# Pacing of the level-2 patch reloads on the sync queue

A Trainium2 kernel in raw Bass, reviewed for correctness before it was run.

## The reference

~~~python
import numpy as np
import jax
import jax.numpy as jnp
def _softmax(x, axis=-1):
    return jax.nn.softmax(x, axis=axis)
def _gelu(x):
    return jax.nn.gelu(x, approximate=True)
def _silu(x):
    return jax.nn.silu(x)
def _sigmoid(x):
    return jax.nn.sigmoid(x)
def _layernorm(x, axis=-1, eps=1e-05):
    m = jnp.mean(x, axis=axis, keepdims=True)
    v = jnp.var(x, axis=axis, keepdims=True)
    return (x - m) / jnp.sqrt(v + eps)
def _scatter_add(tgt, idx, src, axis=0):
    return tgt.at[idx].add(src)
def _segment_sum(src, seg, n):
    return jax.ops.segment_sum(src, seg, n)
kernel_name = 'mk_vit_tower_d1_tok_img768_r4_a4e7ed'
def setup_inputs(seed: int=0):
    np.random.seed(seed)
    _w = jnp.asarray
    def _rec_inputs():
        import jax
        import jax.numpy as jnp
        _rk = jax.random.key(seed)
        x = -0.000596345 + 1.00056 * jax.random.normal(jax.random.fold_in(_rk, 1), (16, 3, 64, 64), jnp.float32)
        return x
    x = _rec_inputs()
    def _L0_tok_setup():
        import jax, jax.numpy as jnp
        import numpy as np
        B = 16
        IMG = 64
        CH = 3
        EMBED = 64
        GP = 16
        PRE = [1, 2, 4]
        N_LEVELS = 3
        FUSED = EMBED * N_LEVELS
        def hilbert_flat_indices(n):
            t = np.arange(n * n, dtype=np.int64)
            x = np.zeros(n * n, dtype=np.int64)
            y = np.zeros(n * n, dtype=np.int64)
            s = 1
            while s < n:
                rx = 1 & t // 2
                ry = 1 & (t ^ rx)
                swap = ry == 0
                flip = swap & (rx == 1)
                x = np.where(flip, s - 1 - x, x)
                y = np.where(flip, s - 1 - y, y)
                x2 = np.where(swap, y, x)
                y2 = np.where(swap, x, y)
                x, y = (x2, y2)
                x = x + s * rx
                y = y + s * ry
                t = t // 4
                s *= 2
            return y * n + x
        def _level(x, idx, W, b, p, gp):
            Bsz, C, H, _ = x.shape
            h = H // p
            t = x.reshape(Bsz, C, h, p, h, p).transpose(0, 2, 4, 3, 5, 1).reshape(Bsz, h * h, p * p * C)
            t = t[:, idx]
            t = t.reshape(Bsz, h * h // gp, gp * p * p * C)
            return t @ W.T + b
        def _interp_linear(x, n_out):
            L = x.shape[1]
            pos = (jnp.arange(n_out, dtype=jnp.float32) + 0.5) * (L / n_out) - 0.5
            pos = jnp.clip(pos, 0.0, L - 1)
            i0 = jnp.floor(pos).astype(jnp.int32)
            i1 = jnp.minimum(i0 + 1, L - 1)
            w = (pos - i0).astype(x.dtype)
            return x[:, i0] * (1.0 - w)[None, :, None] + x[:, i1] * w[None, :, None]
        key = jax.random.key(seed)
        ks = jax.random.split(key, 9)
        inp = {'x': jax.random.normal(ks[0], (B, CH, IMG, IMG), jnp.float32)}
        for i, p in enumerate(PRE):
            din = CH * p * p * GP
            inp[f'W{i}'] = jax.random.normal(ks[1 + 2 * i], (EMBED, din), jnp.float32) * din ** (-0.5)
            inp[f'b{i}'] = jax.random.normal(ks[2 + 2 * i], (EMBED,), jnp.float32) * 0.02
        inp['Wf'] = jax.random.normal(ks[7], (FUSED, FUSED), jnp.float32) * FUSED ** (-0.5)
        inp['bf'] = jax.random.normal(ks[8], (FUSED,), jnp.float32) * 0.02
        for i, p in enumerate(PRE):
            inp[f'idx{i}'] = jnp.asarray(hilbert_flat_indices(IMG // p), jnp.int32)
        return inp
    _L0_tok_all = _L0_tok_setup()
    _L0_tok_in = {k: v for k, v in _L0_tok_all.items() if k in ('W0', 'b0', 'W1', 'b1', 'W2', 'b2', 'Wf', 'bf', 'idx0', 'idx1', 'idx2')}
    del _L0_tok_all
    def _L0_attn_setup():
        import jax, jax.numpy as jnp
        import numpy as np
        EMBED = 192
        HEADS = 12
        HEAD_DIM = EMBED // HEADS
        LN_EPS = 1e-05
        key = jax.random.key(seed)
        k1, k2, k3 = jax.random.split(key, 3)
        B, T = (2, 1024)
        x = jax.random.normal(k1, (B, T, EMBED), dtype=jnp.float32)
        w_qkv = jax.random.normal(k2, (EMBED, 3 * EMBED), dtype=jnp.float32) * EMBED ** (-0.5)
        w_out = jax.random.normal(k3, (EMBED, EMBED), dtype=jnp.float32) * EMBED ** (-0.5)
        b_out = jnp.zeros((EMBED,), dtype=jnp.float32)
        ln_g = jnp.ones((EMBED,), dtype=jnp.float32)
        ln_b = jnp.zeros((EMBED,), dtype=jnp.float32)
        return {'x': x, 'w_qkv': w_qkv, 'w_out': w_out, 'b_out': b_out, 'ln_g': ln_g, 'ln_b': ln_b}
    _L0_attn_all = _L0_attn_setup()
    _L0_attn_in = {k: v for k, v in _L0_attn_all.items() if k in ('w_qkv', 'w_out', 'b_out', 'ln_g', 'ln_b')}
    del _L0_attn_all
    def _L0_ffn_setup():
        import jax, jax.numpy as jnp
        import numpy as np
        D_MODEL = 192
        N_EXPERTS = 16
        TOP_K = 2
        D_FF = 4 * D_MODEL
        B, L = (4, 512)
        key = jax.random.key(seed)
        ks = jax.random.split(key, 6)
        s_in = 1.0 / np.sqrt(D_MODEL)
        s_ff = 1.0 / np.sqrt(D_FF)
        x = jax.random.normal(ks[0], (B, L, D_MODEL), dtype=jnp.float32)
        Wr = jax.random.uniform(ks[1], (N_EXPERTS, D_MODEL), jnp.float32, -s_in, s_in)
        W1 = jax.random.uniform(ks[2], (N_EXPERTS, D_MODEL, D_FF), jnp.float32, -s_in, s_in)
        b1 = jax.random.uniform(ks[3], (N_EXPERTS, D_FF), jnp.float32, -s_in, s_in)
        W2 = jax.random.uniform(ks[4], (N_EXPERTS, D_FF, D_MODEL), jnp.float32, -s_ff, s_ff)
        b2 = jax.random.uniform(ks[5], (N_EXPERTS, D_MODEL), jnp.float32, -s_ff, s_ff)
        return {'x': x, 'Wr': Wr, 'W1': W1, 'b1': b1, 'W2': W2, 'b2': b2}
    _L0_ffn_all = _L0_ffn_setup()
    _L0_ffn_in = {k: v for k, v in _L0_ffn_all.items() if k in ('Wr', 'W1', 'b1', 'W2', 'b2')}
    del _L0_ffn_all
    return {'x': x, 'L0_tok_W0': _L0_tok_in['W0'], 'L0_tok_b0': _L0_tok_in['b0'], 'L0_tok_W1': _L0_tok_in['W1'], 'L0_tok_b1': _L0_tok_in['b1'], 'L0_tok_W2': _L0_tok_in['W2'], 'L0_tok_b2': _L0_tok_in['b2'], 'L0_tok_Wf': _L0_tok_in['Wf'], 'L0_tok_bf': _L0_tok_in['bf'], 'L0_tok_idx0': _L0_tok_in['idx0'], 'L0_tok_idx1': _L0_tok_in['idx1'], 'L0_tok_idx2': _L0_tok_in['idx2'], 'L0_attn_w_qkv': _L0_attn_in['w_qkv'], 'L0_attn_w_out': _L0_attn_in['w_out'], 'L0_attn_b_out': _L0_attn_in['b_out'], 'L0_attn_ln_g': _L0_attn_in['ln_g'], 'L0_attn_ln_b': _L0_attn_in['ln_b'], 'L0_ffn_Wr': _L0_ffn_in['Wr'], 'L0_ffn_W1': _L0_ffn_in['W1'], 'L0_ffn_b1': _L0_ffn_in['b1'], 'L0_ffn_W2': _L0_ffn_in['W2'], 'L0_ffn_b2': _L0_ffn_in['b2']}
def reference(x, L0_tok_W0, L0_tok_b0, L0_tok_W1, L0_tok_b1, L0_tok_W2, L0_tok_b2, L0_tok_Wf, L0_tok_bf, L0_tok_idx0, L0_tok_idx1, L0_tok_idx2, L0_attn_w_qkv, L0_attn_w_out, L0_attn_b_out, L0_attn_ln_g, L0_attn_ln_b, L0_ffn_Wr, L0_ffn_W1, L0_ffn_b1, L0_ffn_W2, L0_ffn_b2):
    import jax
    import jax.numpy as jnp
    def _L0_tok_ref(x, W0, b0, W1, b1, W2, b2, Wf, bf, idx0, idx1, idx2):
        import jax, jax.numpy as jnp
        import numpy as np
        B = 16
        IMG = 64
        CH = 3
        EMBED = 64
        GP = 16
        PRE = [1, 2, 4]
        N_LEVELS = 3
        FUSED = EMBED * N_LEVELS
        def hilbert_flat_indices(n):
            t = np.arange(n * n, dtype=np.int64)
            x = np.zeros(n * n, dtype=np.int64)
            y = np.zeros(n * n, dtype=np.int64)
            s = 1
            while s < n:
                rx = 1 & t // 2
                ry = 1 & (t ^ rx)
                swap = ry == 0
                flip = swap & (rx == 1)
                x = np.where(flip, s - 1 - x, x)
                y = np.where(flip, s - 1 - y, y)
                x2 = np.where(swap, y, x)
                y2 = np.where(swap, x, y)
                x, y = (x2, y2)
                x = x + s * rx
                y = y + s * ry
                t = t // 4
                s *= 2
            return y * n + x
        def _level(x, idx, W, b, p, gp):
            Bsz, C, H, _ = x.shape
            h = H // p
            t = x.reshape(Bsz, C, h, p, h, p).transpose(0, 2, 4, 3, 5, 1).reshape(Bsz, h * h, p * p * C)
            t = t[:, idx]
            t = t.reshape(Bsz, h * h // gp, gp * p * p * C)
            return t @ W.T + b
        def _interp_linear(x, n_out):
            L = x.shape[1]
            pos = (jnp.arange(n_out, dtype=jnp.float32) + 0.5) * (L / n_out) - 0.5
            pos = jnp.clip(pos, 0.0, L - 1)
            i0 = jnp.floor(pos).astype(jnp.int32)
            i1 = jnp.minimum(i0 + 1, L - 1)
            w = (pos - i0).astype(x.dtype)
            return x[:, i0] * (1.0 - w)[None, :, None] + x[:, i1] * w[None, :, None]
        Ws = [(idx0, W0, b0, PRE[0]), (idx1, W1, b1, PRE[1]), (idx2, W2, b2, PRE[2])]
        outs = [_level(x, idx, W, b, p, GP) for idx, W, b, p in Ws]
        n_tokens = outs[0].shape[1]
        outs = [outs[0]] + [_interp_linear(o, n_tokens) for o in outs[1:]]
        y = jnp.concatenate(outs, axis=-1)
        return y @ Wf.T + bf
    def _L0_attn_ref(x, w_qkv, w_out, b_out, ln_g, ln_b):
        import jax, jax.numpy as jnp
        import numpy as np
        EMBED = 192
        HEADS = 12
        HEAD_DIM = EMBED // HEADS
        LN_EPS = 1e-05
        B, T, E = x.shape
        qkv = jnp.einsum('bte,ef->btf', x, w_qkv)
        q, k, v = jnp.split(qkv, 3, axis=-1)
        def split_heads(t):
            return t.reshape(B, T, HEADS, HEAD_DIM).transpose(0, 2, 1, 3)
        q, k, v = map(split_heads, (q, k, v))
        scores = jnp.einsum('bhtd,bhsd->bhts', q, k) / jnp.sqrt(jnp.float32(HEAD_DIM))
        attn = jax.nn.softmax(scores, axis=-1)
        out = jnp.einsum('bhts,bhsd->bhtd', attn, v)
        out = out.transpose(0, 2, 1, 3).reshape(B, T, E)
        y = jnp.einsum('bte,ef->btf', out, w_out) + b_out
        mu = jnp.mean(y, axis=-1, keepdims=True)
        var = jnp.var(y, axis=-1, keepdims=True)
        y = (y - mu) * jax.lax.rsqrt(var + LN_EPS) * ln_g + ln_b
        return y
    def _L0_ffn_ref(x, Wr, W1, b1, W2, b2):
        import jax, jax.numpy as jnp
        import numpy as np
        D_MODEL = 192
        N_EXPERTS = 16
        TOP_K = 2
        D_FF = 4 * D_MODEL
        B, L = (4, 512)
        logits = jnp.einsum('bld,ed->ble', x, Wr)
        probs = jax.nn.softmax(logits, axis=-1)
        top_p, top_idx = jax.lax.top_k(probs, TOP_K)
        gating = jnp.sum(jax.nn.one_hot(top_idx, N_EXPERTS, dtype=probs.dtype) * top_p[..., None], axis=-2)
        gate_e = jnp.moveaxis(gating, -1, 0)
        def step(y, params):
            W1e, b1e, W2e, b2e, ge = params
            h = jax.nn.gelu(jnp.einsum('bld,df->blf', x, W1e) + b1e, approximate=False)
            out = jnp.einsum('blf,fd->bld', h, W2e) + b2e
            return (y + ge[..., None] * out, None)
        y0 = jnp.zeros_like(x)
        y, _ = jax.lax.scan(step, y0, (W1, b1, W2, b2, gate_e))
        return x + y
    h = _L0_tok_ref(x, L0_tok_W0, L0_tok_b0, L0_tok_W1, L0_tok_b1, L0_tok_W2, L0_tok_b2, L0_tok_Wf, L0_tok_bf, L0_tok_idx0, L0_tok_idx1, L0_tok_idx2)
    h = h + _L0_attn_ref(_layernorm(h, axis=-1), L0_attn_w_qkv, L0_attn_w_out, L0_attn_b_out, L0_attn_ln_g, L0_attn_ln_b)
    h = h + _L0_ffn_ref(_layernorm(h, axis=-1), L0_ffn_Wr, L0_ffn_W1, L0_ffn_b1, L0_ffn_W2, L0_ffn_b2)
    return h
_drawn_inputs = setup_inputs
def setup_inputs(seed=0):
    import zlib
    import numpy as np
    out = dict(_drawn_inputs(seed))
    spreads = {'L0_attn_b_out': (0.0, 0.1), 'L0_attn_ln_g': (1.0, 0.2), 'L0_attn_ln_b': (0.0, 0.1)}
    factors = {'L0_ffn_Wr': 3.468,
     'L0_ffn_W1': 3.513,
     'L0_ffn_b1': 8.0,
     'L0_ffn_W2': 3.254,
     'L0_ffn_b2': 8.0}
    for name, (base, spread) in spreads.items():
        noise = np.random.default_rng([zlib.crc32(name.encode()), seed]).standard_normal(out[name].shape)
        drawn = base * np.exp(spread * noise) if base else spread * noise
        out[name] = jnp.asarray(drawn.astype(out[name].dtype))
    for name, factor in factors.items():
        out[name] = (out[name] * factor).astype(out[name].dtype)
    return out
~~~

## The kernel before

This version passed the check below.

Parts that the change does not touch are left out, as marked.

~~~python
import concourse.bass as bass
from concourse import mybir
from contextlib import ExitStack
def vit_tower(nc, x0, x1, x2, w0t, w1t, w2t, b012, wft, bf, idx0, idx1, idx2, w_qkv, w_out, b_out, ln_g, ln_b,
              wrt, ew1, eb1, ew2, eb2, c_ident, c_tri, c_interp1, c_interp2, c_iota, out):
    fp32, bf16, i32, u32 = mybir.dt.float32, mybir.dt.bfloat16, mybir.dt.int32, mybir.dt.uint32
    ALU, ACT, AX = mybir.AluOpType, mybir.ActivationFunctionType, mybir.AxisListType
    ds = bass.ds
    P = 128
    B, T, E = out.shape
    TT = T // P
    NT = B * TT
    GP = 16
    C0, C1, C2 = (a.shape[1] // B for a in (x0, x1, x2))
    T1, T2 = idx1.shape[0] // GP, idx2.shape[0] // GP
    EM = w0t.shape[1]
    KH = E // 2
    HD, HEADS = 16, E // 16
    U, HU = 4, HEADS // 4
    HH = HEADS // 2
    G, GU = HEADS // 4, 4
    TURN, READY = (1, 0, 3, 2), (2, 4, 4)
    NPART = 3
    QPART, KPART = (0, 1, 2, 0, 1, 0), (0, 0, 0, 1, 1, 2)
    KS = len(QPART) * HD
    KM = KS + NPART
    X0, X1, X2 = GP * C0, GP * C1, GP * C2
    QC = 2 * E // P
    STAGE = (slice(0, 2), slice(2, QC))
    RUNS = {0: ((0, 0, P), (1, 0, E - P), (1, E - P, P)), 1: ((2, 0, P),)}
# ... lines 31 to 33 left out
    NE, _, FF = ew1.shape
    FC = FF // P
    TOPK = 2
    PAIRS = TOPK * NT
    NTILE = PAIRS + NE - 1
    SEG = P + NT * P
    RW, PR = E + 16, 16
    OFF = 2 * NT * P + P + 2 * P * PR
    EPS = 1e-5
    SCALE = 1.0 / HD ** 0.5
    slot_d = nc.dram_tensor("slot_rows", (NE * SEG + P * PR, RW), fp32).ap()
    g1_d = nc.dram_tensor("level1_patches", (idx1.shape[0], x1.shape[1]), fp32).ap()
    g2_d = nc.dram_tensor("level2_patches", (idx2.shape[0], x2.shape[1]), fp32).ap()
    o2_d = nc.dram_tensor("level2_rows", (B * T2, E), fp32).ap()
    qk_d = nc.dram_tensor("qk_parts", (2, 2, NPART, E, T), bf16).ap()
    KR, HC = E - P, FC // 2
    w1c_d = nc.dram_tensor("up_rest", (NE, P, FF // 2), fp32).ap()
    NW = 3
    NTOK, FIRST = NT * P, NT * P + P
    pair_d = nc.dram_tensor("pair_rows", (2 * OFF, E), fp32).ap()
    ctx = ExitStack()
    with ctx:
        def sb(name, shape, dt=fp32):
            return ctx.enter_context(nc.sbuf_tensor(name, shape, dt))
        def ps(name, shape):
            return ctx.enter_context(nc.psum_tensor(name, shape, fp32))
        def sem(name):
            return ctx.enter_context(nc.semaphore(name))
# ... lines 62 to 215 left out
        NB = 4
# ... lines 217 to 222 left out
        CT, NC = 4, NT // 4
        end = carve(shared, n_shared)
        pair0, pair1 = end([P, NT, E]), end([P, NT, E])
        BK = ps("BK", [P, 8, 512])
        S, ST, M0, M1 = BK[:, 0:HU, :], BK[:, HU:2 * HU, :], BK[:, 6, :], BK[:, 7, :]
        H = [[BK[:, 2 * p + c // HC, c % HC * P:(c % HC + 1) * P] for c in range(FC)] for p in range(2)]
        XT = [BK[:, 4 + p, :] for p in range(2)]
        Y = [BK[:, 6 + p, 0:E] for p in range(2)]
        names = ("ld_const ld_idx0 ld_idx1 ld_idx2 ga0 ga1 ga2 dve_init pool_init act_xs "
# ... lines 232 to 234 left out
                 "act_yb dve_st2 dve_mv2 dve_yn dve_st3 dve_mv3 dve_x2 dve_lg dve_pick dve_ls dve_cnt dve_pr dve_adr act_ex pe_rk act_xc dve_ln pool_vid st_id0 st_id1 pool_rs1 pool_rs2 pool_rs3 "
                 "pe_wT act_wT pe_wf act_wf dve_wf dve_g1 dve_b pe_x2T_ act_x2T_ pe_o2 dve_o2 st_o2 ld_x2 ld_o2 pe_x1T_ act_x1T_ pe_o1 act_o1 st_g2 st_g1 ld_g1 st_qA0 st_qA1 st_qB0 st_qB1 ld_qk0 ld_qk1 ld_mx0 ld_mx1 pool_var1 pool_var2 pool_var3 pool_ln pool_h2 pool_r "
                 "r_dve r_diagd pe_row pe_tot r_tab "
                 "m_x0 m_x1 m_x2 m_x3 m_wa0 m_wa1 m_wa2 m_wb0 m_wb1 m_wb2 m_b0 m_b1 m_b2 m_tr m_xT m_s1 m_gelu m_s2 m_y "
# ... lines 239 to 241 left out
        N_QK = 16 * (NPART + len(KPART))
        n_const = 16 * 19
        block = ctx.enter_context(nc.Block())
        LAST = B - 1
# ... lines 246 to 355 left out
                wait_prev(pe, s["m_gelu"], t - 1)
                for c in range(FC):
                    nc.tensor.matmul(H[p][c], w1a[w][:, c * P:(c + 1) * P], xtT[p][:, 0, :],
                                     start=(c % HC == 0), stop=False, skip_group_check=True)
                for c in range(HC):
                    for h in range(2):
                        k = slice(h * KR, (h + 1) * KR)
                        last = nc.tensor.matmul(H[p][h * HC + c], w1c[w][k, c * P:(c + 1) * P], xtT[p][k, 1, :],
                                                start=False, stop=True, skip_group_check=True)
                last.then_inc(s["m_s1"], 1)
            def down(t):
                p, w = t % 2, t % NW
                pe.wait_ge(s["m_gelu"], t + 1)
                pe.wait_ge(s[f"m_wb{w}"], 16 * (t // NW) + 32)
                wait_prev(pe, s["m_y"], t - 1)
                for c in range(FC):
                    last = nc.tensor.matmul(Y[p], hT[p][:, c * P:(c + 1) * P], w2b[w][:, c, :],
                                            start=(c == 0), stop=(c == FC - 1))
                last.then_inc(s["m_s2"], 1)
            rows_T(0)
            up(0)
            rows_T(1)
            for t in range(1, NTILE):
                up(t)
                if t + 1 < NTILE:
                    rows_T(t + 1)
                down(t - 1)
            down(NTILE - 1)
        def moe_scalar(act):
            nc.scalar.activation(warm[:, :], epsc[:, 0:1], ACT.Gelu)
            act.wait_ge(s["dve_b1"], 1)
            for t in range(NTILE):
                p = t % 2
                act.wait_ge(s["m_s1"], t + 1)
                wait_prev(act, s["m_s2"], t - 1)
                for c in range(FC):
                    last = nc.scalar.activation(hT[p][:, c * P:(c + 1) * P], H[p][c], ACT.Gelu, bias=b1t[:, c, t:t + 1])
                last.then_inc(s["m_gelu"], 1)
        def moe_vector(dve):
            done = [0]
            def then(ins):
                done[0] += 1
                ins.then_inc(s["r_dve"], 1)
                dve.wait_ge(s["r_dve"], done[0])
            V = nc.vector
            dve.wait_ge(s["pe_tot"], 1)
            V.tensor_scalar(tot[:, 0:NE], M1[:, 0:NE], float(-P), None, ALU.add)
            then(V.tensor_scalar(r_ci[:, :], M1[:, 0:NE], -1.0, None, ALU.add))
            then(V.tensor_scalar(r_ti[:, :], r_ci[:, :], P.bit_length() - 1, None, ALU.arith_shift_right))
            then(V.tensor_copy(r_te[0][:, :], r_ti[:, :]))
            c, d, sh = 0, 1, 1
            while sh < NE:
                V.tensor_copy(r_te[d][:, 0:sh], r_te[c][:, 0:sh])
                then(V.tensor_tensor(r_te[d][:, sh:NE], r_te[c][:, sh:NE], r_te[c][:, 0:NE - sh], ALU.add))
                c, d, sh = d, c, 2 * sh
            ends = r_te[c]
            then(V.tensor_scalar(r_le[:, :], ends[:, :], pid[:, 0:1], None, ALU.is_le))
            V.tensor_tensor(r_st[:, :], r_le[:, :], ends[:, :], ALU.mult)
            then(V.tensor_reduce(r_e[:, :], r_le[:, :], AX.X, ALU.add))
            V.tensor_reduce(r_s[:, :], r_st[:, :], AX.X, ALU.max)
            then(V.tensor_scalar(r_oh[:, :], iota[:, 0:NE + 1], r_e[:, 0:1], None, ALU.is_equal))
            V.tensor_tensor(r_x4[:, 0:1], pid[:, :], r_s[:, :], ALU.subtract)
            then(V.tensor_tensor(r_oh[:, :], r_oh[:, :], tot[:, :], ALU.mult))
            V.tensor_scalar(r_x4[:, 1:2], r_x4[:, 0:1], float(P), float(P), ALU.mult, ALU.add)
            then(V.tensor_reduce(r_t[:, :], r_oh[:, :], AX.X, ALU.add))
            then(V.tensor_tensor(r_t[:, :], r_t[:, :], r_x4[:, 1:2], ALU.min))
            V.tensor_tensor(r_x4[:, 2:3], r_x4[:, 1:2], r_t[:, :], ALU.subtract)
            V.scalar_tensor_tensor(r_x4[:, 3:4], r_e[:, :], float(SEG), r_t[:, :], ALU.mult, ALU.add)
            then(V.tensor_scalar(r_e[:, :], r_e[:, :], float(NE - 1), None, ALU.min))
            V.tensor_scalar(r_diag[:, 0, :], ident[:, :], r_e[:, 0:1], None, ALU.mult).then_inc(s["r_diagd"], 1)
            V.tensor_scalar(r_diag[:, 1, :], ident[:, :], r_x4[:, 3:4], None, ALU.mult).then_inc(s["r_diagd"], 1)
            V.tensor_scalar(r_diag[:, 2, :], ident[:, :], r_x4[:, 2:3], None, ALU.mult).then_inc(s["r_diagd"], 1)
            dve.wait_ge(s["pe_row"], 1)
            r_tf, r_at, r_dup = (BK[:, 0, k * P:k * P + NTILE] for k in range(3))
            V.tensor_copy(rowi[:, :], r_at)
            V.tensor_scalar(r_new[:, 0:NW], BK[:, 0, 0:NW], 0.0, None, ALU.not_equal)
            V.tensor_copy(r_tfs[:, :], r_tf)
            then(V.tensor_copy(tab[:, :], r_tf))
            V.tensor_tensor(r_new[:, NW:NTILE], r_tfs[:, NW:NTILE], r_tfs[:, 0:NTILE - NW], ALU.not_equal) \
                .then_inc(s["r_tab"], 1)
            V.tensor_scalar(b1e[:, :], r_tfs[0:NE, :], pid[0:NE, 0:1], None, ALU.is_equal).then_inc(s["r_hot"], 1)
            V.tensor_scalar(offm[:, :], r_dup, pid[:, 0:1], float(OFF), ALU.is_gt, ALU.mult)
            dve.wait_ge(s["pe_b1"], 1)
            V.tensor_copy(b1t[:, :, :], BK[:, 1, 0:FC * NTILE].rearrange("p (c t) -> p c t", t=NTILE)) \
                .then_inc(s["dve_b1"], 1)
            def rows_T(t):
                p = t % 2
                dve.wait_ge(s["m_tr"], t + 1)
                V.tensor_tensor(t_dst[:, t:t + 1], xt[t % NB][:, E:E + 1], offm[:, t:t + 1], ALU.add)
                wait_prev(dve, s["m_s1"], t - 1)
                V.tensor_copy(xtT[p][:, 0, :], XT[p][:, 0:P])
                V.tensor_copy(xtT[p][0:KR, 1, :], XT[p][0:KR, P:2 * P])
                V.tensor_copy(xtT[p][KR:P, 1, :], XT[p][0:KR, P:2 * P]).then_inc(s["m_xT"], 1)
            def biased(t):
                p, w, r = t % 2, t % NW, t % NB
                dve.wait_ge(s["m_s2"], t + 1)
                dve.wait_ge(s[f"m_b{w}"], 16 * (t // NW) + 32)
                wait_prev(dve, s[f"m_sc{r}"], 16 * (t // NB))
                V.tensor_tensor(ysum[r][:, :], Y[p], b2b[w][:, :], ALU.add).then_inc(s["m_y"], 1)
            for t in range(3):
                rows_T(t)
            for t in range(NTILE):
                biased(t)
                if t + 3 < NTILE:
                    rows_T(t + 3)
                if t == 4:
                    then(V.tensor_reduce(r_sum[:, :], ex[:, :, 0:NE], AX.X, ALU.add))
                if t == 5:
                    then(V.reciprocal(r_gate[0], r_sum[:, :]))
                    then(V.tensor_tensor(r_gate[1], ex[:, :, NE + 1], r_gate[0], ALU.mult))
            dve.wait_ge(s["pool_r"], B)
            for c in range(NC):
                dve.wait_ge(s[f"ld_p{c}"], 32)
                for k, rows in ((0, pair0), (1, pair1)):
                    for t in range(c * CT, (c + 1) * CT):
                        last = V.scalar_tensor_tensor(hr[:, t, :], rows[:, t, :], r_gate[k][:, t:t + 1], hr[:, t, :],
                                                      ALU.mult, ALU.add)
                    last.then_inc(s["c_out" if k else "c_first"], 1)
                    if k == 0:
                        dve.wait_ge(s["c_first"], c + 1)
        def moe_gpsimd(pool):
            def place(t):
                pool.wait_ge(s["m_y"], t + 1)
                nc.gpsimd.indirect_dma_start(pair_d, bass.IndirectOffsetOnAxis(t_dst[:, t:t + 1], 0),
                                             ysum[t % NB][:, :], None).then_inc(s[f"m_sc{t % NB}"], 16)
            for t in range(NTILE):
                place(t)
        @block.sync
        def _(sp):
            sp.dma_start(i0[:, :, :], idx0.rearrange("(c p g) -> p c g", c=TT, g=GP)).then_inc(s["ld_idx0"], 16)
            sp.dma_start(i2[:, :], idx2.rearrange("(p c) -> p c", p=P)).then_inc(s["ld_idx2"], 16)
            sp.dma_start(i1[:, :], idx1.rearrange("(p c) -> p c", p=P)).then_inc(s["ld_idx1"], 16)
            consts = [
                (ident[:, :], c_ident), (tri[:, :], c_tri), (iota[:, :], c_iota),
                (w0s[:, :], w0t),
                (w1s[:, :, :], w1t.rearrange("(c p) e -> p c e", p=KH)),
                (w2s[:, :, :], w2t.rearrange("(c p) e -> p c e", p=P)),
                *((bcol[:, l:l + 1], b012[l * EM:(l + 1) * EM, :]) for l in range(3)),
                (wf[:, :, :], wft.rearrange("(l e) n -> e l n", l=3)),
                (bf_b[:, :], bf.rearrange("a n -> (a n)").partition_broadcast(P)),
                (hl[X0:X0 + T2, :], c_interp2), (hl[X0 + T2:P, :], c_interp1),
                (wqkv[:, :, :], w_qkv.rearrange("(c p) n -> p c n", p=KH)),
                (wo[0:KH, :, :], w_out.rearrange("(c p) n -> p c n", p=KH)),
                (wo[KH:KH + 1, 1, :], b_out.rearrange("(a n) -> a n", a=1)),
                (wr[:, :, :], wrt.rearrange("(c p) n -> p c n", p=KH)),
                (lng_b[:, :], ln_g.partition_broadcast(P)),
                (lnb_b[:, :], ln_b.partition_broadcast(P)),
            ]
            for dst, src in consts:
                sp.dma_start(dst, src).then_inc(s["ld_const"], 16)
            sp.dma_start(b1r[:, :], eb1).then_inc(s["ld_b1"], 16)
            def a_mx(m, p, v):
                sp.wait_ge(s["act_nmT"], 2 * m + v + 1)
                sp.dma_start(qs[p][KS:KM, v * HH:(v + 1) * HH, :], nmT[:, v, :]).then_inc(s[f"ld_mx{v}"], 16)
            def st_qk(n, p, which):
                apart(sp)
                sp.wait_ge(s["pool_k3" if which else "pool_q3"], n + 1)
                for c, lo, hi in RUNS[which]:
                    at, w = (c * P + lo) % E, (c * P + lo) // E
                    sp.dma_start(qk_d[p, w][:, at:at + hi - lo, :].rearrange("b r t -> r b t"), qk[lo:hi, :, c, :]) \
                        .then_inc(s[f"st_q{'B' if which else 'A'}{p}"], 16)
            def ld_qk(n, p, which):
                m = half(n, p)
                wait_prev(sp, s["pe_st"], U * (n - 1))
                sp.wait_ge(s[f"st_qA{p}"], 48 * m + 48)
                if which:
                    sp.wait_ge(s[f"st_qB{p}"], 16 * m + 16)
                src = qk_d[p, which]
                if which:
                    for at, part in enumerate(KPART):
                        sp.dma_start(ks[p][at * HD:(at + 1) * HD, :, :],
                                     src[part].rearrange("(d h) t -> d h t", d=HD)).then_inc(s[f"ld_qk{p}"], 16)
                    return
                at = 0
                for nq in range(NPART, 0, -1):
                    sp.dma_start(qs[p][at * HD:(at + nq) * HD, :, :],
                                 src[0:nq].rearrange("b (d h) t -> b d h t", d=HD)).then_inc(s[f"ld_qk{p}"], 16)
                    at += nq
            def st_up(e):
                for h in range(2):
                    sp.dma_start(w1c_d[ds(e, 1), h * KR:(h + 1) * KR, :].rearrange("a k f -> (a k) f"),
                                 ew1[ds(e, 1), P:E, h * (FF // 2):(h + 1) * (FF // 2)].rearrange("a k f -> (a k) f")) \
                        .then_inc(s["st_w1c"], 16)
            def step(i, p, on):
                q = 1 - p
                if on(1):
                    st_qk(i + 1, q, 0)
                    st_qk(i + 1, q, 1)
                    ld_qk(i + 1, q, 0)
                if on(0):
                    a_mx(i, p, 0)
                if on(1):
                    ld_qk(i + 1, q, 1)
                if on(0):
                    a_mx(i, p, 1)
                if on(1):
                    st_up(i + 1)
            rows = g2_d.rearrange("(t g) (b c) -> b t g c", g=GP, c=C2)
            def ld_x2(lo, hi):
                for b in range(lo, hi):
                    at = b % B2 * T2
                    sp.dma_start(x2r[at:at + T2, b // B2, :].rearrange("t (g c) -> t g c", c=C2), rows[b]) \
                        .then_inc(s["ld_x2"], 16)
            sp.wait_ge(s["ga2"], 16 * (T2 * GP // P))
            sp.dma_start(g2_d.rearrange("(p c) n -> p c n", p=P), g2[:, :, :]).then_inc(s["st_g2"], 16)
            sp.wait_ge(s["st_g2"], 16)
            ld_x2(0, B // 4)
            sp.wait_ge(s["ga1"], 16 * (T1 * GP // P))
            sp.dma_start(g1_d.rearrange("(p c) n -> p c n", p=P), g1r[:, :, :]).then_inc(s["st_g1"], 16)
            ld_x2(B // 4, B // 2)
            sp.wait_ge(s["st_g1"], 16)
            sp.dma_start(g1[:, :, :], g1_d.rearrange("(t g) n -> t g n", g=GP)).then_inc(s["ld_g1"], 16)
            ld_x2(B // 2, B)
            sp.wait_ge(s["dve_o2"], 1)
            sp.dma_start(o2_d.rearrange("(k q) e -> q k e", q=P), o2s[:, :, :]).then_inc(s["st_o2"], 16)
            sp.wait_ge(s["st_o2"], 16)
            sp.wait_ge(s["dve_g1"], 1)
            sp.dma_start(hrow[X0:X0 + T2, :, :], o2_d.rearrange("(b t) e -> t b e", t=T2)).then_inc(s["ld_o2"], 16)
            assert NE == B
            over_images(sp, step, 0, 1, 3)
            moe_loads(sp)
        @block.tensor
        def _(pe):
            pe.wait_ge(s["ld_const"], n_const)
            pe.wait_ge(s["dve_init"], 3)
            def transpose(dst, src, n):
                return nc.tensor.matmul(dst, src, ident[0:n, 0:n], start=True, stop=True, is_transpose=True)
            def fold():
                flat = BK[:, 0:2, :].rearrange("p b n -> p (b n)")
                for c in range(NX2):
                    transpose(flat[0:EM, c * P:(c + 1) * P], w2s[:, c, :], P)
                for c in range(NX1):
                    transpose(flat[0:EM, X2 + c * KH:X2 + (c + 1) * KH], w1s[:, c, :], KH)
                transpose(flat[0:EM, X2 + X1:X2 + X1 + X0], w0s[:, :], X0).then_inc(s["pe_wT"], 1)
                pe.wait_ge(s["act_wT"], 1)
                for c in range(NX2):
                    nc.tensor.matmul(BK[:, 2 + c // 2, c % 2 * E:(c % 2 + 1) * E], wT[:, c * P:(c + 1) * P], wf[:, 2, :],
                                     start=True, stop=True)
                for c in range(NX1):
                    at = X2 + c * KH
                    nc.tensor.matmul(BK[0:KH, 5, c * E:(c + 1) * E], wT[:, at:at + KH], wf[:, 1, :], start=True, stop=True)
                nc.tensor.matmul(BK[0:X0, 6, 0:E], wT[:, X2 + X1:X2 + X1 + X0], wf[:, 0, :], start=True, stop=True)
                pe.wait_ge(s["dve_b"], 1)
                for l in range(3):
                    last = nc.tensor.matmul(BK[:, 6, E:2 * E], brep[:, l, :], wf[:, l, :], start=(l == 0), stop=(l == 2))
                last.then_inc(s["pe_wf"], 1)
            def level2():
                pe.wait_ge(s["ld_x2"], 16 * B)
                pe.wait_ge(s["act_wf"], 1)
                for k in range(B // B2):
                    for c in range(NX2):
                        at = k * NX2 + c
                        last = transpose(BK[:, at // 4, at % 4 * P:(at % 4 + 1) * P], x2r[:, k, c * P:(c + 1) * P], P)
                last.then_inc(s["pe_x2T_"], 1)
                pe.wait_ge(s["dve_wf"], 1)
                pe.wait_ge(s["dve_g1"], 1)
                for b in range(B):
                    for c in range(NX1):
                        at = b * NX1 + c
                        last = transpose(BK[0:KH, 3 + at // 8, at % 8 * T1:(at % 8 + 1) * T1],
                                         g1t[:, b, c * KH:(c + 1) * KH], T1)
                last.then_inc(s["pe_x1T_"], 1)
                pe.wait_ge(s["act_x2T_"], 1)
                for k in range(B // B2):
                    for c in range(NX2):
                        last = nc.tensor.matmul(BK[:, 7, k * E:(k + 1) * E], x2Ts[:, k, c, :], w2f[:, c, :],
                                                start=(c == 0), stop=(c == NX2 - 1))
                last.then_inc(s["pe_o2"], 1)
            def level1():
                pe.wait_ge(s["act_x1T_"], 1)
                pe.wait_ge(s["dve_o2"], 1)
                for b in range(B):
                    for c in range(NX1):
                        last = nc.tensor.matmul(BK[P - T1:P, b // 2, b % 2 * E:(b % 2 + 1) * E], x1Ts[:, b, c, :],
                                                w1f[:, c, :], start=(c == 0), stop=(c == NX1 - 1))
                    if b % 2:
                        last.then_inc(s["pe_o1"], 1)
                pe.wait_ge(s["act_o1"], B // 2)
                pe.wait_ge(s["dve_wf"], 2)
                pe.wait_ge(s["ld_o2"], 16)
            def f_xT(n):
                for c in range(TT):
                    last = transpose(M0[0:X0, c * P:(c + 1) * P], xs0[:, c, :, :].rearrange("p g c -> p (g c)"), P)
                last.then_inc(s["pe_xT"], 1)
            def f_h(n):
                pe.wait_ge(s["act_xT"], n + 1)
                for c in range(TT):
                    last = nc.tensor.matmul(M0[:, c * E:(c + 1) * E], hl[:, c * P:(c + 1) * P],
                                            hrow[:, ds(n, 1), :].rearrange("p a e -> p (a e)"), start=True, stop=True)
                last.then_inc(s["pe_h"], 1)
            def f_x1T(n):
                pe.wait_ge(s["dve_x1"], n + 1)
                for c in range(2):
                    for t in range(TT):
                        last = transpose(M0[0:KH, (c * TT + t) * P:(c * TT + t + 1) * P],
                                         xn1[:, t, c * KH:(c + 1) * KH], P)
                last.then_inc(s["pe_x1T"], 1)
            def f_qk(n, p, which, free, done):
                pe.wait_ge(free, n + 1)
                for c in range(QC)[STAGE[which]]:
                    for k in range(2):
                        last = nc.tensor.matmul(M0[:, c % 2 * T:(c % 2 + 1) * T], wqkv[:, k, c * P:(c + 1) * P],
                                                x1T_[p][:, k, :], start=(k == 0), stop=(k == 1))
                last.then_inc(done, 1)
            def f_v(n, p):
                pe.wait_ge(s["act_x1T"], n + 1)
                for t in range(TT):
                    for c in range(2):
                        last = nc.tensor.matmul(M0[:, t * E:(t + 1) * E], x1T_[p][:, c, t * P:(t + 1) * P],
                                                wqkv[:, c, 2 * E:3 * E], start=(c == 0), stop=(c == 1))
                last.then_inc(s["pe_v"], 1)
            def a_s(i, p, u):
                if u == 0:
                    pe.wait_ge(s[f"ld_qk{p}"], N_QK * half(i, p) + N_QK)
                wait_prev(pe, s["dve_max"], U * i + u)
                for t in range(TT):
                    for a in range(HU):
                        h = HU * u + a
                        last = nc.tensor.matmul(S[:, a, t * T:(t + 1) * T], qs[p][0:KS, h, t * P:(t + 1) * P],
                                                ks[p][0:KS, h, :], start=True, stop=True)
                last.then_inc(s["pe_s"], 1)
            def a_nmT(i, v):
                pe.wait_ge(s["pool_nm"], 2 * i + v + 1)
                for t in range(TT):
                    last = nc.tensor.matmul(M1[0:NPART * HH, t * P:(t + 1) * P],
                                            nm[:, v, t, :, :].rearrange("p a h -> p (a h)"), ident16[:, :],
                                            start=True, stop=True)
                last.then_inc(s["pe_nmT"], 1)
            def a_st(i, p, u, dst=ST, free=0):
                if u in (1, 3):
                    pe.wait_ge(s[f"ld_mx{u // 2}"], 16 * (i + 1))
                wait_prev(pe, s["act_exp"], U * i + TURN.index(u) - free)
                for t in range(TT):
                    for a in range(HU):
                        h = HU * u + a
                        last = nc.tensor.matmul(dst[:, a, t * T:(t + 1) * T], ks[p][:, h, t * P:(t + 1) * P],
                                                qs[p][:, h, :], start=True, stop=True)
                last.then_inc(s["pe_st"], 1)
            def a_pv(i, p, g, dst=M1):
                if g == 0:
                    pe.wait_ge(s["act_v"], i + 1)
                pe.wait_ge(s["act_exp"], U * i + READY[g])
                for t in range(TT):
                    for a in range(GU):
                        last = nc.tensor.matmul(dst[32 * a:32 * a + 32, 0:T], v[p][:, t, GU * g + a, :],
                                                pT[:, GU * g + a, t * T:(t + 1) * T],
                                                start=(t == 0), stop=(t == TT - 1))
                last.then_inc(s["pe_pv"], 1)
            def b_oT(j, t, dst=M1):
                if t == 0 or dst is not M1:
                    pe.wait_ge(s["act_oT"], G * j + G)
                else:
                    pe.wait_ge(s["dve_on"], TT * j + t)
                for g in range(G):
                    last = transpose(dst[:, g * P:(g + 1) * P], oT[:, g, t * P:(t + 1) * P], P)
                last.then_inc(s["pe_oT"], 1)
            def b_onT(j, dst=M1):
                pe.wait_ge(s["dve_on"], TT * j + TT)
                for c in range(2):
                    for t in range(TT):
                        f = on[:, t, :, :].rearrange("p h d -> p (h d)")
                        last = transpose(dst[0:KH, (c * TT + t) * P:(c * TT + t + 1) * P],
                                         f[:, c * KH:(c + 1) * KH], P)
                last.then_inc(s["pe_onT"], 1)
            def b_y(j):
                pe.wait_ge(s["act_onT"], j + 1)
                for t in range(TT):
                    for c in range(2):
                        last = nc.tensor.matmul(M1[:, t * E:(t + 1) * E],
                                                onT[0:KH + c, (c * TT + t) * P:(c * TT + t + 1) * P], wo[0:KH + c, c, :],
                                                start=(c == 0), stop=(c == 1))
                last.then_inc(s["pe_yat"], 1)
            def b_x2T(j, dst=M1):
                pe.wait_ge(s["dve_x2"], j + 1)
                for c in range(2):
                    for t in range(TT):
                        last = transpose(dst[0:KH, (c * TT + t) * P:(c * TT + t + 1) * P],
                                         x2c[:, t, c * KH:(c + 1) * KH], P)
                last.then_inc(s["pe_x2T"], 1)
            def b_lg(j, dst=M0):
                pe.wait_ge(s["act_x2T"], j + 1)
                for t in range(TT):
                    for c in range(2):
                        last = nc.tensor.matmul(dst[:, TT * E + t * NE:TT * E + (t + 1) * NE],
                                                x2T[:, (c * TT + t) * P:(c * TT + t + 1) * P], wr[:, c, :],
                                                start=(c == 0), stop=(c == 1))
                last.then_inc(s["pe_lg"], 1)
            def b_rank(j, p):
                pe.wait_ge(s["dve_cnt"], j + 1)
                f = slice(TT * E, TT * E + TT * NE)
                nc.tensor.matmul(M0[:, f], tri16[:, :], cnt[:, :, :].rearrange("p t e -> p (t e)"), start=True, stop=False)
                nc.tensor.matmul(M0[:, f], ones16[:, :], cum[:, p, :, :].rearrange("p t e -> p (t e)"),
                                 start=False, stop=True).then_inc(s["pe_rk"], 1)
            def step(i, p, on):
                q = 1 - p
                if on(0):
                    if on(-1):
                        pe.wait_ge(s["act_oT"], G * i)
                    else:
                        pe.wait_ge(s["act_nmT"], 2 * i + 1)
                    a_nmT(i, 1)
# ... lines 757 to 1476 left out
def kernel(**inputs):
# ... lines 1478 to 1483 left out
    B, C, H, _ = x.shape
    T, P = 256, 128
# ... lines 1486 to 1492 left out
    arrays = {
# ... lines 1494 to 1504 left out
        "c_iota": np.tile(np.arange(P, dtype=np.float32), (P, 1)),
# ... lines 1506 to 1508 left out
    args = [nc.dram_tensor(n, v.shape, mybir.dt.from_np(v.dtype), kind="ExternalInput").ap()
            for n, v in arrays.items()]
    args.append(nc.dram_tensor("out", (B, T, 192), mybir.dt.float32, kind="ExternalOutput").ap())
# ... lines 1512 to 1515 left out
~~~

## The change

The sixteen per-image loads that bring the level-2 patches back from `g2_d` into `x2r` were issued on the sync queue with no wait on `ld_x2` between them. The change limits how many are outstanding: from the fifth load on, the queue first waits until all but the newest few have been counted on `ld_x2`, so that two to four loads are in flight at a time. This is meant to keep the many short runs from piling up beside the level-1 store and reload that share the DMA engines. Destinations, sources and the final count that the tensor engine waits for stay as they were.

~~~diff
--- before.py
+++ after.py
@@ -552,8 +552,10 @@
                     st_up(i + 1)
             rows = g2_d.rearrange("(t g) (b c) -> b t g c", g=GP, c=C2)
             def ld_x2(lo, hi):
                 for b in range(lo, hi):
+                    if b >= 4:
+                        sp.wait_ge(s["ld_x2"], 16 * (b // 2 * 2 - 2))
                     at = b % B2 * T2
                     sp.dma_start(x2r[at:at + T2, b // B2, :].rearrange("t (g c) -> t g c", c=C2), rows[b]) \
                         .then_inc(s["ld_x2"], 16)
             sp.wait_ge(s["ga2"], 16 * (T2 * GP // P))
~~~

## The check

The check is the build for the chip, then a run in the instruction-level simulator with its race detector on. The run must end, and the outputs must be finite and agree with the reference within bounds. The ways it can end:

A. it passes
B. a data race: two accesses to the same memory (SBUF, PSUM or DRAM) that nothing orders, a PSUM bank conflict among them
C. a semaphore race: a wait that different increments can meet, or an increment or clear that is not ordered with a wait and can change what the wait sees
D. deadlock or hang: instructions wait on each other for ever, whether the build finds the cycle, the simulator stops, or the run times out
E. NaN or inf turns up in an output or on the way
F. wrong values: finite, but they differ from the reference by more than the check allows
G. a read of memory that was never written or still holds another tile's data, or an access out of bounds
H. the build refuses the kernel: no space, an operand or instruction that the hardware rules do not allow, or a check of the builder such as low-precision accumulation
I. the chip stops the program with an error

## The review, before the run

Only `ld_x2` changes. It issues B = 16 loads in three calls, (0,4), (4,8) and (8,16). Each load adds 16 to `s["ld_x2"]`.

**Deadlock.** The new threshold is `16 * (b // 2 * 2 - 2)`.
- The thresholds are 32 for b = 4 and 5, 64 for 6 and 7, 96 for 8 and 9, and so on up to 192 for 14 and 15.
- Before load b, 16·b has been promised: 64 at b = 4 and 240 at b = 15. Every threshold is below that and reachable.
- The loads waited for depend only on `st_g2`, which has already been waited for. The sync queue cannot block itself.
- Later work on this queue (`st_g1`, `ld_g1`, `st_o2`) is only delayed, and no earlier load needs it. No cycle.

**Data ordering.**
- Source: `sp.wait_ge(s["st_g2"], 16)` precedes the first load. Safe.
- Destination: `x2r[at:at + T2, b // B2, :]` with T2 = 16 and eight images per block gives disjoint regions. No slot is reused, so the new wait protects no bytes.
- Reader: `level2` on the tensor engine still waits `pe.wait_ge(s["ld_x2"], 16 * B)`, which is 256, the whole count. Safe.
- `g1r`, `g1_d` and `g1` keep their waits on `ga1`, `st_g1` and `ld_g1`. Safe.

**What the semaphore wait means.** This is the doubtful place.
- At b = 4, loads 0 to 3 have been issued and nothing has waited on any of them. Up to 64 increments are outstanding and the wait asks for 32.
- Any two complete loads can supply 32. So can partial completions of all four, since one load's +16 can arrive as separate increments from several DMA engines.
- At b = 6 the threshold is 64 with 96 issued. At b = 8 it is 96 with 128 issued. At b = 14 it is 192 with 224 issued. Every new threshold lies strictly inside the outstanding range, 32 or 48 below the issued total.
- The loads share one issuing queue, but that does not order their completions. The Trainium skill's DMA page says completion is not FIFO per issuing engine, and that two in-flight DMAs sharing a semaphore let a later one's increments fill an earlier one's count.
- So "the oldest two have landed" is not what `wait_ge(..., 32)` establishes. Different increments can meet it. A detector that checks semaphore use for determinism should object, even though no data depends on the wait.

**Comparison with the rest of the kernel.** The visible DMA waits whose counts can be followed avoid this shape.
- `ga1`, `ga2`, `ld_const`, `st_g2` and `st_g1` are waited for at their whole count.
- `ld_qk0`/`ld_qk1`, `ld_mx0`/`ld_mx1`, `st_qA0`/`st_qA1` and `ld_p{c}` are split by parity, half or chunk, and each wait equals all that has been issued on that semaphore.
- `m_sc{r}` has one semaphore per slot, with a wait before the slot's next use.
- `ld_x2` becomes the only visible DMA semaphore waited on below its issued count. Pacing that fits the pattern would use alternating semaphores, or wait for the full issued count before the next pair.

**The rest.** Shapes, dtypes, access patterns, PSUM banks and numerics are untouched. The threshold is a Python integer, so there is no new build constraint. No memory is read earlier than before.

The least trust goes to `sp.wait_ge(s["ld_x2"], 16 * (b // 2 * 2 - 2))`, first reached at b = 4. It passes only if the detector treats one queue's completions as ordered, or ignores waits that guard no data.

Chances: A 20%, B 3%, C 73%, D 1%, E 0.5%, F 0.5%, G 0.5%, H 1%, I 0.5%.

Forecast: C

## The result

The version failed with a semaphore race.

~~~text
SemaphoreRace: SP (I-85) waits for semaphore $185 ld_x2 >= 32, which can be met by SP (I-78) (incremented it to 16), SP (I-79) (incremented it to 32) and also by SP (I-80) (incremented it to 48), SP (I-81) (incremented it to 64): on hardware the wait may pass after either.
~~~

## The repair

A later version passed the same check. Against the failing version:

~~~diff
--- before.py
+++ after.py
@@ -547,20 +547,20 @@
                 if on(1):
                     ld_qk(i + 1, q, 1)
                 if on(0):
                     a_mx(i, p, 1)
                 if on(1):
                     st_up(i + 1)
             rows = g2_d.rearrange("(t g) (b c) -> b t g c", g=GP, c=C2)
             def ld_x2(lo, hi):
                 for b in range(lo, hi):
-                    if b >= 4:
-                        sp.wait_ge(s["ld_x2"], 16 * (b // 2 * 2 - 2))
+                    if b and b % (B // 4) == 0:
+                        sp.wait_ge(s["ld_x2"], 16 * b)
                     at = b % B2 * T2
                     sp.dma_start(x2r[at:at + T2, b // B2, :].rearrange("t (g c) -> t g c", c=C2), rows[b]) \
                         .then_inc(s["ld_x2"], 16)
             sp.wait_ge(s["ga2"], 16 * (T2 * GP // P))
             sp.dma_start(g2_d.rearrange("(p c) n -> p c n", p=P), g2[:, :, :]).then_inc(s["st_g2"], 16)
             sp.wait_ge(s["st_g2"], 16)
             ld_x2(0, B // 4)
             sp.wait_ge(s["ga1"], 16 * (T1 * GP // P))
             sp.dma_start(g1_d.rearrange("(p c) n -> p c n", p=P), g1r[:, :, :]).then_inc(s["st_g1"], 16)
~~~

## Why

The fault is the added pair of lines in `ld_x2`:

`if b >= 4:`
`sp.wait_ge(s["ld_x2"], 16 * (b // 2 * 2 - 2))`

All sixteen loads count on one semaphore, 16 each. At b = 4 the threshold is 16 · (4 − 2) = 32. By then the call `ld_x2(0, B // 4)` has issued loads 0 to 3, and the sync queue has waited on none of them. Up to 64 increments can therefore arrive while the wait asks for 32.

The tool's message shows exactly this. The wait for `ld_x2 >= 32` "can be met by" I-78 and I-79, which it counts to 16 and 32, "and also by" I-80 and I-81, which it counts to 48 and 64. Those four steps are the first four loads. The same threshold is used at b = 5, but there a fifth load would already be outstanding and the count would run to 80. The list ends at 64, which fits the wait at b = 4.

One issuing queue does not settle which loads meet the wait. Each load finishes on the DMA engines in its own time. The value 32 can come from loads 0 and 1, from loads 2 and 3, or from parts of all four, so the wait does not say which loads have landed. The change is described as waiting until "all but the newest few have been counted", and this wait does not establish which loads those are.

The later waits have the same form. At even b the threshold is 32 below what has been issued, and at odd b it is 48 below: 64 against 96 at b = 6, and 192 against 224 at b = 14. The tool stopped at the first, so it reported nothing about the others in this run.

The repair replaces both lines:

`if b and b % (B // 4) == 0:`
`sp.wait_ge(s["ld_x2"], 16 * b)`

With B = 16 the wait now falls at b = 4, 8 and 12, for 64, 128 and 192. Before load b exactly 16 · b has been issued, so each wait asks for everything outstanding. Only the completion of all earlier loads can meet it.

Both changed lines matter. The new threshold removes the ambiguity, and the new condition sets the pace at groups of four. With the failing condition and the threshold `16 * b`, each wait would also be for the whole count, but every load from the fifth on would be issued alone (not run). Nothing else in the diff changes.

This cures the fault rather than hiding it from the check: the wait now has one meaning, namely that all earlier loads have landed. The price is that the loads drain completely at each group boundary, where the failing version tried to keep some in flight.

The tensor engine's `pe.wait_ge(s["ld_x2"], 16 * B)` asks for 256, the whole count. It is the same in both versions and was never at fault.

The evidence does not settle whether either form of pacing gains time, since no timing is shown.

## On a chip

On this code only the checker objects: every load writes its own region of `x2r`, the source is complete after the wait on `st_g2`, and the reader waits for the full 256, so an early pass would only loosen the pacing. That rests on the code, with the Trainium skill's page "DMA: Bandwidth & Descriptors" for the point that an intermediate semaphore value does not tell which bytes have landed. Neither version was run on a chip.

## The review in hindsight

The review was right, and it named the place and the value in the message: the wait first reached at b = 4, asking for 32 with 64 outstanding.

The deciding step was to put the threshold beside the amount already issued, "Every new threshold lies strictly inside the outstanding range, 32 or 48 below the issued total", and then to refuse to take one issuing queue as an order of completion.

It also kept two questions apart. It showed that no byte depends on the new wait, and did not let that close the separate question of what the wait means. A reader who stopped at the harmless data ordering would have forecast a pass.

Its second suggestion, to "wait for the full issued count before the next pair", rests on the same principle as the repair, which uses groups of four instead of pairs.

One small gap: "eight images per block" is stated without a line. The rearrangement of `o2_d` into rows of P supports it, since B · T2 = 256 rows make two blocks of 128.

## What to carry to other kernels

When a change adds a wait to throttle DMAs, write down for each wait the threshold and the total already issued on that semaphore. If the threshold is smaller, and no earlier wait has closed the gap, different loads can meet it, and the checker can report a semaphore race even where no data depends on the wait, as it did here. Loads from one queue that share a semaphore do not complete in a known order, so wait for the whole issued count at a group boundary, as the passing version does. The skill's DMA page advises one semaphore per in-flight slot as the way to wait for a particular load.
